# A change to a kernel

A Trainium2 kernel in raw Bass for eight cores. Each change is traced through the code before it is run; then its result is given, and at the end why.

## The inputs

From the reference program:

~~~python
kernel_name = 'mk_recurrent_d1_jaxref_1024_ae3cca'
def setup_inputs(seed: int = 0):
    np.random.seed(seed)
    _w = jnp.asarray
    def _L0_attn_setup():
        import jax, jax.numpy as jnp
        import numpy as np
        B_SZ, L, H, P = (4, 4096, 1024, 1024)
        R_MIN, R_MAX, MAX_PHASE = (0.0, 1.0, 6.28)
        key = jax.random.key(seed)
        ks = jax.random.split(key, 8)
        inputs = jax.random.normal(ks[0], (B_SZ, L, H), dtype=jnp.float32)
        u1 = jax.random.uniform(ks[1], (P,))
        nu = -0.5 * jnp.log(u1 * (R_MAX ** 2 - R_MIN ** 2) + R_MIN ** 2)
        nu_log = jnp.log(nu)
        u2 = jax.random.uniform(ks[2], (P,))
        theta_log = jnp.log(MAX_PHASE * u2)
        B_re = jax.random.normal(ks[3], (P, H)) * jnp.sqrt(0.5 / P)
        B_im = jax.random.normal(ks[4], (P, H)) * jnp.sqrt(0.5 / P)
        C_re = jax.random.normal(ks[5], (H, P)) * jnp.sqrt(1.0 / H)
        C_im = jax.random.normal(ks[6], (H, P)) * jnp.sqrt(1.0 / H)
        D = jax.random.normal(ks[7], (H,))
        diag_lambda = jnp.exp(-jnp.exp(nu_log) + 1j * jnp.exp(theta_log))
        gamma_log = jnp.log(jnp.sqrt(1.0 - jnp.abs(diag_lambda) ** 2))
        return {'inputs': inputs, 'nu_log': nu_log.astype(jnp.float32), 'theta_log': theta_log.astype(jnp.float32), 'B_re': B_re.astype(jnp.float32), 'B_im': B_im.astype(jnp.float32), 'C_re': C_re.astype(jnp.float32), 'C_im': C_im.astype(jnp.float32), 'D': D.astype(jnp.float32), 'gamma_log': gamma_log.astype(jnp.float32)}
    _L0_attn_in = _L0_attn_setup()
    def _L0_ffn_setup():
        import jax, jax.numpy as jnp
        import numpy as np
        HIDDEN = 1024
        INTER = 4096
        key = jax.random.key(seed)
        k1, k2, k3, k4, k5 = jax.random.split(key, 5)
        hidden_states = jax.random.normal(k1, (4, 2048, HIDDEN), dtype=jnp.float32)
        W1 = jax.random.normal(k2, (HIDDEN, INTER), dtype=jnp.float32) * (1.0 / np.sqrt(HIDDEN))
        b1 = jax.random.normal(k3, (INTER,), dtype=jnp.float32) * 0.02
        W2 = jax.random.normal(k4, (INTER, HIDDEN), dtype=jnp.float32) * (1.0 / np.sqrt(INTER))
        b2 = jax.random.normal(k5, (HIDDEN,), dtype=jnp.float32) * 0.02
        return {'hidden_states': hidden_states, 'W1': W1, 'b1': b1, 'W2': W2, 'b2': b2}
    _L0_ffn_in = _L0_ffn_setup()
    _d = {
        "L0_attn_inputs": _L0_attn_in["inputs"],
        "L0_attn_nu_log": _L0_attn_in["nu_log"],
        "L0_attn_theta_log": _L0_attn_in["theta_log"],
        "L0_attn_B_re": _L0_attn_in["B_re"],
        "L0_attn_B_im": _L0_attn_in["B_im"],
        "L0_attn_C_re": _L0_attn_in["C_re"],
        "L0_attn_C_im": _L0_attn_in["C_im"],
        "L0_attn_D": _L0_attn_in["D"],
        "L0_attn_gamma_log": _L0_attn_in["gamma_log"],
        "L0_ffn_W1": _L0_ffn_in["W1"],
        "L0_ffn_b1": _L0_ffn_in["b1"],
        "L0_ffn_W2": _L0_ffn_in["W2"],
        "L0_ffn_b2": _L0_ffn_in["b2"],
    }
    _x0 = _d["L0_attn_inputs"]
    _d["L0_attn_inputs"] = jax.random.normal(jax.random.fold_in(jax.random.key(seed), 1), (8, 8192, 1024), dtype=_x0.dtype)
    del _x0
    return _d
~~~

## The kernel

This version passes the check below. Parts that the changes do not touch are left out, as marked.

~~~python
import numpy as np
from contextlib import ExitStack
import concourse.bass as bass
import concourse.mybir as mybir
from concourse.bass_utils import run_bass_kernel_spmd
F32 = mybir.dt.float32
BF16 = mybir.dt.bfloat16
AF = mybir.ActivationFunctionType
ALU = mybir.AluOpType
H = 1024
I = 4096
T = 8192
N = 512
# ... lines 14 to 16 left out
TB = N // 128
EPS = 1e-5
# ... lines 19 to 21 left out
K0 = 2
# ... lines 23 to 25 left out
FIRST = (ORDER + [("W2", _i) for _i in range(4)] + [("C", 0), ("C", 1)]
         + [("W2", _i) for _i in range(4, 8)] + [("C", 2), ("C", 3)])
NCH = len(FIRST)
PLACE = {c: i for i, c in enumerate(FIRST)}
# ... lines 30 to 36 stand in the diff
N_ALL = len(STEPS)
INDEX = {c: n for n, c in enumerate(STEPS)}
SLOTS = 6
GATE_SLOT = 6
SLOT, BEFORE = [], []
_free, _last = [0, 1, 2, GATE_SLOT], {}
for _n in range(N_ALL):
    if _n == N_COPY:
# ... lines 45 to 51 stand in the diff
    BEFORE.append(_last.get(_s))
    _last[_s] = _n
CASTS, LOADS, KEEPS, ORIGS = [], [], [], []
for _n in range(N_ALL):
    _b = BEFORE[_n]
    _c, _l, _k, _o = (CASTS[_b], LOADS[_b], KEEPS[_b], ORIGS[_b]) if _b is not None else (0, 0, 0, 0)
    CASTS.append(_c + (_n < NCH))
# ... lines 59 to 65 stand in the diff
OUTS = [(0, 0, 0), (0, 0, 1), (1, 1, 0), (1, 1, 1), (1, 0, 0), (1, 0, 1), (0, 1, 0), (0, 1, 1)]
P0, P1, P2, P3 = (4, 5), (6, 7), (0, 1), (2, 3)
OUT_BANK = [P0[0], P0[1], P2[0], P2[1], P3[0], P3[1], P1[0], P1[1]]
def build_program():
    nc = bass.Bass("TRN2", target_bir_lowering=False)
    x_d = nc.dram_tensor("x", [T, H], F32, kind="ExternalInput")
    w_d = nc.dram_tensor("w", [NCH, 128, 4096], F32, kind="ExternalInput")
    par_d = nc.dram_tensor("par", [128, 56], F32, kind="ExternalInput")
    dv_d = nc.dram_tensor("Dv", [H], F32, kind="ExternalInput")
# ... lines 75 to 80 stand in the diff
        return es.enter_context(nc.sbuf_tensor(name, shape, dtype))
    def sem(name):
        return es.enter_context(nc.semaphore(name))
# ... lines 84 to 92 left out
    xt = [sb(f"xt{i}", [128, TB * H], F32) for i in range(2)]
# ... lines 94 to 104 left out
    lnp = sb("lnp", [128, 16], F32)
    lnf = sb("lnf", [128, 16], F32)
    gmv = sb("gmv", [128, 8], F32)
    ident = sb("ident", [128, 128], BF16)
    vv = [vx[:, 2 * i * N:2 * (i + 1) * N] for i in range(4)]
    xn = vx
# ... lines 111 to 114 left out
    slots = ring + [gg.bitcast(BF16)]
    xT_of = [xT, ring[3]]
    xsr_of = [xsr, ring[4]]
    xsi_of = [xsi, ring[5]]
    xn_first = [vx, ring[4]]
    PS = es.enter_context(nc.psum_tensor("PS", [128, 4096], F32))
    def bk(b, n=1):
        return PS[:, b * 512:(b + n) * 512]
    d_par = sem("d_par")
    d_rows = sem("d_rows")
    d_x0 = [sem(f"d_x0_{i}") for i in range(TB)]
    d_x = [sem(f"d_x{i}") for i in range(2)]
    d_cast = [sem(f"d_cast{i}") for i in range(SLOTS + 1)]
    d_w = [sem(f"d_w{i}") for i in range(SLOTS)]
    d_keep = [sem(f"d_keep{i}") for i in range(SLOTS + 1)]
    d_sum = [sem(f"d_sum{i}") for i in range(SLOTS)]
# ... lines 131 to 136 stand in the diff
    t_p2 = sem("t_p2")
# ... lines 138 to 145 left out
    a_vv = sem("a_vv")
    a_h1 = sem("a_h1")
    a_sqrt = sem("a_sqrt")
    a_norm = sem("a_norm")
# ... lines 150 to 156 left out
    v_eps = sem("v_eps")
    v_ln = sem("v_ln")
# ... lines 159 to 162 left out
    v_out = sem("v_out")
    v_m5 = sem("v_m5")
    v_s = sem("v_s")
    v_piece = sem("v_piece")
# ... lines 167 to 171 left out
    sdp = ab[:, 32:48]
# ... lines 173 to 179 stand in the diff
    def xt_half(k, h):
        return bass.AP(xt[k % 2], h * 512, [[TB * H, 128], [H, TB], [1, 512]])
    def consumed(n):
# ... lines 183 to 189 stand in the diff
                return (t_p2, 4 * (i // 4) + i % 4 + 1) if i % 4 < 3 else (t_w2, 2 * i + 2)
# ... lines 191 to 200 left out
        return {M1: (t_m1, 4 * kk + second + 2), M2: (end, 8 * k + 2),
                M5: (t_m5, 4 * kk + second + 2), M6: (t_m6, 4 * kk + second + 2),
                M7: (end, 8 * k + 4), M4: (end, 8 * k + 6),
# ... lines 204 to 217 stand in the diff
        if kind == "W2":
# ... lines 219 to 222 left out
    def blocks_in(n, loc, count):
        at, step = block_place(*STEPS[n][1:])
        return bass.AP(wt_d.ap().tensor, at + loc * step, [[4096, 128], [step, count], [1, 1024]])
    def fast_source(kind, i):
        if kind == "V2":
            at = 2 * LOC[PRODUCTS[i // 2]] + i % 2
            made_of = [("W2", 4 * g + 2 * (i % 2) + q) for g in range(2) for q in range(2)]
        else:
            at = 14 + LOC[PRODUCTS[i]]
            made_of = [("C", 2 * g + q) for g in range(2) for q in range(2)]
        return bass.AP(wt_d.ap().tensor, at * 128 * 4096, [[4096, 128], [1, 4096]]), made_of
    def piece_rows(t, j):
        g, s, tb = j // 8, (j % 8) // 4, j % 4
        return bass.AP(t.ap().tensor, (s * N + tb * 128) * H + g * 256,
                       [[H, 128], [512, 2], [1, 256]])
    def piece_tile(j):
        if j in (4, 5):
            return yy[:, (j - 4) * 512:(j - 3) * 512]
        if j < 8:
            return vxf[:, (j % 6) * 512:(j % 6 + 1) * 512]
        return xt[1][:, (j - 8) * 512:(j - 7) * 512]
    def halves(ap):
        return ap.rearrange("p (a b) -> p a b", a=2)
    def ended(k, bank):
        if k < K0:
            return 8 + bank + 1
# ... lines 249 to 255 stand in the diff
                if BEFORE[n] < NCH:
                    eng.wait_ge(*kept(BEFORE[n]))
        def keep(n):
            eng.wait_ge(*landed(n))
# ... lines 260 to 272 stand in the diff
            if kind in ("V2", "VC"):
                src, made_of = fast_source(kind, i)
                for c in made_of:
                    eng.wait_ge(*kept(INDEX[(0,) + c]))
            else:
                src = copy_of((kind, i))
                eng.wait_ge(*kept(INDEX[(0, kind, i)]))
            eng.dma_start(ring[SLOT[n]][:, :], src).then_inc(d_w[SLOT[n]], 16)
        for tb in range(TB):
            eng.dma_start(xt[0][:, tb * H:(tb + 1) * H],
                          bass.AP(x_d.ap().tensor, tb * 128 * H, [[H, 128], [1, H]])
                          ).then_inc(d_x0[tb], 16)
# ... lines 285 to 311 stand in the diff
                eng.dma_start(out_rows(k - 1, 0), xt_half(k - 1, 0)).then_inc(d_out[0], 16)
            if c == 7 and k > K0:
                eng.wait_ge(v_out, 8 * k)
                eng.dma_start(out_rows(k - 1, 1), xt_half(k - 1, 1)).then_inc(d_out[1], 16)
# ... lines 316 to 322 stand in the diff
                eng.dma_start(xt[(k + 1) % 2][:, :], x_rows(k + 1)
                              ).then_inc(d_x[(k + 1) % 2], 16)
        k = NSTEP - 1
        for j, (b, h, q) in enumerate(OUTS):
            tb = 2 * b + q
            eng.wait_ge(v_out, 8 * k + j + 1)
            eng.dma_start(bass.AP(out_d.ap().tensor, (k * N + tb * 128) * H + h * 512,
                                  [[H, 128], [1, 512]]),
                          xt[k % 2][:, tb * H + h * 512:tb * H + (h + 1) * 512]
                          ).then_inc(d_out[h], 16)
        eng.wait_ge(d_rows, 32)
# ... lines 334 to 340 stand in the diff
                eng.wait_ge(t_w1, 64)
# ... lines 342 to 381 stand in the diff
            eng.wait_ge(*landed(n))
            return slots[SLOT[n]]
        def transposes(k, c):
            b = xT_bank(k, c)
            src = xn_first[k] if k < K0 else xn
            if k >= K0:
                if c >= 2:
                    eng.wait_ge(a_xT, 8 * k + c - 1)
                else:
                    eng.wait_ge(v_c, ended(k - 1, b))
# ... lines 392 to 398 stand in the diff
                                  ident[:, :], start=True, stop=True)
            inst.then_inc(t_xT, 1)
        def bu_first():
# ... lines 402 to 404 left out
            for kc in range(CH):
                eng.wait_ge(a_xT, kc + 1)
                for comp in range(2):
                    inst = eng.matmul(bk(comp), w[:, comp * 1024 + kc * 128:
# ... lines 409 to 413 left out
            inst.then_inc(t_bu, 1)
        def bu_of(w, mi, p, right):
            for comp in range(2):
                for kc in range(CH):
                    o = mi * 2048 + comp * 1024 + kc * 128
                    inst = eng.matmul(bk(2 * (p % 2) + comp), w[:, o:o + 128],
                                      right[:, kc * N:(kc + 1) * N],
                                      start=(kc == 0), stop=(kc == CH - 1))
            inst.then_inc(t_bu, 1)
        def h1_of(w, ml, p, right):
            for kc in range(CH):
                o = ml * 1024 + kc * 128
                inst = eng.matmul(bk(4 + p % 4), w[:, o:o + 128],
                                  right[:, kc * N:(kc + 1) * N],
# ... lines 428 to 441 stand in the diff
                eng.wait_ge(a_h1, p - 3)
# ... lines 443 to 456 stand in the diff
            bu_pair(0, 1)
# ... lines 458 to 464 stand in the diff
                    for s in range(2):
                        for ml in range(4):
                            w1_pair(s, ch, ml)
            eng.wait_ge(a_vv, 16)
            eng.wait_ge(a_h1, 64)
# ... lines 470 to 472 left out
        def w2_pair(g):
            for q in range(4):
                w = chunk(0, "W2", 4 * g + q)
                for s in range(2):
                    for tb in range(TB):
                        b = 4 * s + tb
                        if q == 0 and g == 1:
# ... lines 480 to 486 stand in the diff
                if q < 3:
                    inst.then_inc(t_p2, 1)
        def cx_pair(g):
            if g == 0:
                eng.wait_ge(v_xs, 16)
            for q in range(2):
                w = chunk(0, "C", 2 * g + q)
                for s in range(2):
                    for tb in range(TB):
                        b = 4 * s + tb
                        if q == 0:
                            eng.wait_ge(v_f, 8 * g + b + 1)
# ... lines 499 to 505 stand in the diff
                            inst.then_inc(t_c, 1)
                        if (g, q, s) == (1, 1, 1):
                            if tb == 0:
                                eng.wait_ge(a_norm, TB * (K0 + 1))
                            transposes(K0, 2 * tb)
                            transposes(K0, 2 * tb + 1)
                if q == 0:
                    inst.then_inc(t_p2, 1)
        def bu(k, i):
            w = chunk(k, "B", i)
            for mi in range(2):
                m = 2 * i + mi
                if m >= 2:
                    eng.wait_ge(a_vv, 8 * k + m - 1)
# ... lines 520 to 522 left out
        def w1(k, i):
            w = chunk(k, "W1", i)
            for ml in range(4):
                mi = 4 * i + ml
                if mi >= 4:
                    eng.wait_ge(a_h1, 32 * k + mi - 3)
                else:
                    eng.wait_ge(v_c, ended(k - 1, 4 + mi))
# ... lines 531 to 537 left out
        def w2_fast(k):
            kk = k - K0
            def block(p, q, half, w, left, bank, start):
# ... lines 541 to 545 left out
                if half == 0 and q == 1:
                    inst.then_inc(t_vc, 1)
                return inst
            for half in range(2):
                w = chunk(k, "V2", 2 * M1 + half)
                for q in range(2):
                    eng.wait_ge(a_h1, 32 * k + 29 + q)
                    inst = block(M1, q, half, w, lambda j, q: a11(h1, 0, j, q), P0[q], True)
                    if half == 1:
                        inst.then_inc(t_m1, 1)
            for half in range(2):
                w = chunk(k, "V2", 2 * M2 + half)
                for q in range(2):
                    eng.wait_ge(a_h1, 32 * (k + 1))
# ... lines 560 to 652 left out
        eng.wait_ge(a_norm, TB)
# ... lines 654 to 682 left out
    def m5_view(q):
        return bass.AP(h1f, (24 + 4 * q) * 256 + 128, [[8192, 128], [256, 4], [1, 128]])
    def quarters(ap):
# ... lines 686 to 697 stand in the diff
                    eng.wait_ge(d_op[j], 16)
            for tb in range(TB):
                o = 8 * (k % 2) + tb
# ... lines 701 to 718 stand in the diff
            if k == K0 and c == 0:
                eng.wait_ge(v_out, 8)
# ... lines 721 to 725 left out
        def evict_vv(k, m):
            eng.wait_ge(t_bu, 8 * k + m + 1)
            if 8 * k + m >= 4:
                eng.wait_ge(v_u, 8 * k + m - 3)
            eng.activation(vv[m % 4], bk(2 * (m % 2), 2), AF.Identity,
                           scale=gam_t[:, m:m + 1]).then_inc(a_vv, 1)
        def evict_h1(k, mi):
            eng.wait_ge(t_w1, 32 * k + mi + 1)
            if k == K0 and mi == 16:
                eng.wait_ge(v_out, 16)
            if k > K0 and mi in (0, 4, 8, 12):
                eng.wait_ge(v_out, 8 * (k - 1) + {0: 3, 4: 4, 8: 7, 12: 8}[mi])
            eng.activation(h1[:, mi * N:(mi + 1) * N], bk(4 + mi % 4), AF.Relu,
                           bias=b1[:, mi:mi + 1]).then_inc(a_h1, 1)
        def evict_pair_vv(p):
            m = FIRST_BU[p][1]
            eng.wait_ge(t_bu, p + 1)
            if p >= 4:
                eng.wait_ge(v_u, p - 3)
            eng.activation(vv[p % 4], bk(2 * (p % 2), 2), AF.Identity,
                           scale=gam_t[:, m:m + 1]).then_inc(a_vv, 1)
        def evict_pair_h1(p):
            s, mi = FIRST_H1[p]
            eng.wait_ge(t_w1, p + 1)
            if s == 1:
                eng.wait_ge(a_norm, 2 * TB)
# ... lines 752 to 757 stand in the diff
            elif j < 6:
                eng.wait_ge(v_xs, 16)
            elif j < 8:
                eng.wait_ge(d_op[j - 6], 16)
            else:
                eng.wait_ge(t_w2, 16)
            eng.dma_start(halves(piece_tile(j)), piece_rows(x_d, j)).then_inc(d_xp[j % 8], 16)
# ... lines 765 to 768 left out
        def skip_pair(j):
            p = 8 * ((j % 8) // 4) + j % 4
            if j == 0:
                eng.wait_ge(v_xs, 16)
            if j >= 4:
                eng.wait_ge(v_out, j - 3)
            eng.wait_ge(d_xp[j % 8], 16 * (j // 8 + 1))
            eng.activation(pq[:, (j % 4) * 512:(j % 4 + 1) * 512], piece_tile(j), AF.Identity,
                           scale=lnf[:, p:p + 1], bias=lnf[:, p + 4:p + 5]).then_inc(a_d, 1)
        def first_pass():
            for c in range(CH):
# ... lines 780 to 817 stand in the diff
                gate_pair(j)
            for j in range(8, 16):
                load_piece(j)
# ... lines 821 to 829 left out
        def copy(src, dst):
            eng.activation(bk(dst), bk(src), AF.Identity).then_inc(a_cp, 1)
# ... lines 832 to 835 left out
        def skip_norm(k, j):
# ... lines 837 to 842 left out
            else:
                eng.wait_ge(v_out, 8 * k + j - 4 + 1)
# ... lines 845 to 847 left out
        def w2_fast(k):
            kk = k - K0
            eng.wait_ge(a_h1, 32 * (k + 1))
# ... lines 851 to 857 left out
            eng.wait_ge(a_vv, 8 * (k + 1))
# ... lines 859 to 873 left out
        def c_fast(k):
# ... lines 875 to 883 left out
            for q in range(2):
                eng.wait_ge(t_m5, 4 * kk + 2 + q + 1)
                eng.activation(m5_view(q), quarters(bk(P3[q])), AF.Identity).then_inc(a_m5, 1)
# ... lines 887 to 905 left out
# ... lines 906 to 919 stand in the diff
# ... lines 920 to 928 left out
    def vector_program(eng):
        count = {}
        def mark(inst, sem_=v_seq):
            count[sem_.name] = count.get(sem_.name, 0) + 1
            inst.then_inc(sem_, 1)
            return sem_, count[sem_.name]
        def view(t, off, dims):
            return bass.AP(t, off, dims)
        def mv(tb):
            return gmv[:, 2 * tb:2 * tb + 2]
        def ln_stats(k):
            eng.wait_ge(*x_landed(k))
            for tb in range(TB):
                for j in range(2):
                    done = mark(eng.bn_stats(st[:, tb * 12 + 6 * j:tb * 12 + 6 * j + 6],
                                             xt[k % 2][:, tb * H + 512 * j:tb * H + 512 * j + 512]))
            o = 8 * (k % 2)
            eng.wait_ge(*done)
# ... lines 947 to 978 stand in the diff
            rnd = tiny8[:, :]
            eng.wait_ge(a_tab, 4)
            t = mark(eng.tensor_scalar(rnd, th, 1.0 / TWO_PI, None, ALU.mult))
# ... lines 982 to 1037 left out
        def state(m, p, xr, xi):
# ... lines 1039 to 1046 left out
            eng.wait_ge(a_vv, p + 1)
# ... lines 1048 to 1065 left out
            mark(eng.scalar_tensor_tensor(carry[:, 2 * m:2 * m + 2], e, c512[:, m:m + 1], tiny[:, :],
# ... lines 1067 to 1073 stand in the diff
            mark(eng.tensor_tensor(xr[:, m * N:(m + 1) * N], P1[:, 0:N], P2[:, 0:N], ALU.subtract))
# ... lines 1075 to 1079 left out
        def skip_pair(j):
            d = pq[:, (j % 4) * 512:(j % 4 + 1) * 512]
            if j == 0:
                eng.wait_ge(d_rows, 32)
            eng.wait_ge(a_d, j + 1)
            t = mark(eng.tensor_tensor(halves(d), halves(d), row_half(d_rep, j), ALU.mult))
            eng.wait_ge(*t)
        def gate_pair(j):
            if j == 0:
                eng.wait_ge(*kept(max(n for n in range(NCH) if SLOT[n] == GATE_SLOT)))
# ... lines 1090 to 1092 left out
        def combine_pair(j):
# ... lines 1094 to 1099 left out
            t = mark(eng.tensor_tensor(d, d, gate_tile(j), ALU.mult))
            eng.wait_ge(*t)
# ... lines 1102 to 1110 stand in the diff
            eng.wait_ge(*t)
            t = mark(eng.tensor_tensor(b22, b22, b11, ALU.subtract))
            eng.wait_ge(*t)
            mark(eng.tensor_tensor(b21, b21, b22, ALU.subtract), v_piece)
        def tiles(t, row, off, n):
            return view(t, off, [[row, 128], [N, n], [1, 128]])
        def h_sums_early(k):
            eng.wait_ge(a_h1, 32 * (k + 1))
# ... lines 1119 to 1209 left out
        def gate_view(j):
# ... lines 1211 to 1228 stand in the diff
            sums(16)
# ... lines 1230 to 1252 left out
        def step_end_fast(k):
# ... lines 1254 to 1287 left out
            combine_fast(k, 6)
# ... lines 1289 to 1303 stand in the diff
            for m in range(CH):
# ... lines 1305 to 1314 left out
def lay_out(B_re, B_im, C_re, C_im, W1, W2):
# ... lines 1316 to 1324 stand in the diff
           L0_attn_B_im, L0_attn_C_re, L0_attn_C_im, L0_attn_D,
           L0_attn_gamma_log, L0_ffn_W1, L0_ffn_b1, L0_ffn_W2, L0_ffn_b2):
    def f32(a):
        return np.ascontiguousarray(np.asarray(a, dtype=np.float32))
    x = f32(L0_attn_inputs)
    columns = [f32(a).reshape(-1, 128).T for a in
# ... lines 1331 to 1345 left out
~~~

## The check

Each version is built for the chip and then run in the instruction-level simulator with its race detector on. The run must end, and the outputs must be finite and agree with the reference within bounds. A version can fail by a data race, a semaphore race, a deadlock, NaN or inf, wrong values, a read of memory that it has not written, or a refusal by the build. The simulator fills memory that was never written with NaN and refuses most reads of bytes that still belong to an earlier tile.

## Change 1, to the kernel above

~~~diff
--- before.py
+++ after.py
@@ -30,7 +30,7 @@
 N_COPY = len(ORDER)
 PRODUCTS = ["b11", "b21", "t1", "t2", "t3", "t4", "b22"]
 M1, M2, M5, M6, M7, M4, M3 = range(7)
-LOC = {"b11": 0, "b21": 1, "b22": 2, "t1": 3, "t4": 4, "t3": 5, "t2": 6}
+LOC = {"b11": 0, "b21": 1, "b22": 2, "t1": 3, "t4": 4, "t2": 5, "t3": 6}
 FAST_ORDER = ORDER + [("V2", _i) for _i in range(14)] + [("VC", _i) for _i in range(7)]
 STEPS = [(0, kind, i) for kind, i in FIRST] + [(k, kind, i) for k in range(K0, NSTEP)
                                                for kind, i in FAST_ORDER]
@@ -45,7 +45,7 @@
         _free.remove(GATE_SLOT)
         _free.append(3)
     if _n == NCH:
-        _free += [4, 5]
+        _free[3:3] = [4, 5]
     _s = _free.pop(0)
     _free.append(_s)
     SLOT.append(_s)
@@ -59,7 +59,9 @@
     LOADS.append(_l + (_n >= NCH))
     KEEPS.append(_k + (_n < N_COPY))
     ORIGS.append(_o + (N_COPY <= _n < NCH))
-FIRST_BU = [(s, 2 * i + mi) for i in range(4) for s in range(2) for mi in range(2)]
+PRE_FROM = NCH - 4
+FIRST_BU = ([(s, m) for s in range(2) for m in range(4)]
+            + [(s, 2 * i + mi) for i in range(2, 4) for s in range(2) for mi in range(2)])
 FIRST_W1 = ([(0, 0), (0, 1), (1, 0), (1, 1)]
             + [(s, ch) for ch in range(2, 8) for s in range(2)])
 FIRST_H1 = [(s, 4 * ch + ml) for s, ch in FIRST_W1 for ml in range(4)]
@@ -75,6 +77,7 @@
     b2_d = nc.dram_tensor("b2", [H], F32, kind="ExternalInput")
     out_d = nc.dram_tensor("out", [T, H], F32, kind="ExternalOutput")
     wb_d = nc.dram_tensor("wb", [N_COPY, 128, 4096], BF16, kind="Internal")
+    pre_d = nc.dram_tensor("pre", [4, 128, 1024], BF16, kind="Internal")
     wt_d = nc.dram_tensor("wt", [21, 128, 4096], BF16, kind="Internal")
     es = ExitStack()
     def sb(name, shape, dtype):
@@ -131,6 +134,8 @@
     d_orig = [sem(f"d_orig{i}") for i in range(SLOTS)]
     d_xp = [sem(f"d_xp{i}") for i in range(8)]
     d_op = [sem(f"d_op{i}") for i in range(8)]
+    d_oq = [sem(f"d_oq{i}") for i in range(8)]
+    d_pre = [sem(f"d_pre{i}") for i in range(4)]
     d_out = [sem(f"d_out{i}") for i in range(2)]
     t_bu = sem("t_bu")
     t_w1 = sem("t_w1")
@@ -173,7 +178,7 @@
     def x_rows(k):
         return bass.AP(x_d.ap().tensor, k * N * H, [[H, 128], [128 * H, TB], [1, H]])
     def x_landed(k):
-        return d_x[k % 2], 16 * ((k + 1) // 2)
+        return d_x[k % 2], 16 * (k // 2)
     def out_rows(k, h):
         return bass.AP(out_d.ap().tensor, k * N * H + h * 512,
                        [[H, 128], [128 * H, TB], [1, 512]])
@@ -183,7 +188,7 @@
         k, kind, i = STEPS[n]
         if n < NCH:
             if kind == "B":
-                return t_bu, 4 * i + 4
+                return t_bu, 6 + 2 * i if i < 2 else 4 * i + 4
             if kind == "W1":
                 return t_w1, 12 + 4 * i if i < 2 else 8 * i + 8
             if kind == "W2":
@@ -204,14 +209,14 @@
                 M3: (end, 8 * k + 8)}[i // 2 if kind == "V2" else i]
     def landed(n):
         if n < NCH:
-            return d_cast[SLOT[n]], 16 * CASTS[n]
+            return d_cast[SLOT[n]], 16 * CASTS[n] + 16 * (n >= PRE_FROM)
         return d_w[SLOT[n]], 16 * LOADS[n]
     def kept(n):
         if n >= N_COPY:
             return d_sum[SLOT[n]], 16 * ORIGS[n]
         return d_keep[SLOT[n]], 16 * KEEPS[n]
     def orig_kept(n):
-        return d_orig[SLOT[n]], 32 * ORIGS[n]
+        return d_orig[SLOT[n]], 16 * ORIGS[n]
     def copy_of(c):
         return bass.AP(wb_d.ap().tensor, PLACE[c] * 128 * 4096, [[4096, 128], [1, 4096]])
     def block_place(kind, i):
@@ -249,7 +254,7 @@
         return 8 * k + OUT_BANK.index(bank) + 1
     def sync_program(eng):
         def slot_free(n):
-            if n == NCH + 4:
+            if n == NCH + 3:
                 eng.wait_ge(t_c, 16)
             if BEFORE[n] is not None:
                 eng.wait_ge(*consumed(BEFORE[n]))
@@ -260,13 +265,12 @@
             eng.dma_start(copy_of(STEPS[n][1:]), slots[SLOT[n]][:, :]).then_inc(d_keep[SLOT[n]], 16)
         def keep_blocks(n):
             eng.wait_ge(*landed(n))
-            eng.dma_start(blocks_in(n, 0, 2), slots[SLOT[n]][:, 0:2048].rearrange(
-                "p (a b) -> p a b", a=2)).then_inc(d_orig[SLOT[n]], 16)
-            eng.dma_start(blocks_in(n, 2, 1), slots[SLOT[n]][:, 3072:4096].rearrange(
-                "p (a b) -> p a b", a=1)).then_inc(d_orig[SLOT[n]], 16)
-        def store_piece(j):
-            eng.wait_ge(v_out, j + 1)
-            eng.dma_start(piece_rows(out_d, j), halves(piece_tile(j))).then_inc(d_op[j % 8], 16)
+            eng.dma_start(blocks_in(n, 0, 3), slots[SLOT[n]][:, 0:3072].rearrange(
+                "p (a b) -> p a b", a=3)).then_inc(d_orig[SLOT[n]], 16)
+        def keep_sums(n):
+            eng.wait_ge(v_piece, n - N_COPY + 1)
+            eng.dma_start(blocks_in(n, 3, 4), slots[SLOT[n]][:, :].rearrange(
+                "p (a b) -> p a b", a=4)).then_inc(d_sum[SLOT[n]], 16)
         def load(n):
             k, kind, i = STEPS[n]
             slot_free(n)
@@ -285,27 +289,40 @@
             if tb == 0:
                 eng.dma_start(par[:, :], par_d.ap()).then_inc(d_par, 16)
         eng.wait_ge(*landed(0))
-        eng.dma_start(xt[1][:, :], x_rows(1)).then_inc(d_x[1], 16)
-        eng.wait_ge(d_x[1], 16)
+        for tb in range(TB):
+            eng.dma_start(xt[1][:, tb * H:(tb + 1) * H],
+                          bass.AP(x_d.ap().tensor, (N + tb * 128) * H, [[H, 128], [1, H]])
+                          ).then_inc(d_x0[tb], 16)
+        eng.wait_ge(*landed(3))
         for n in range(N_COPY):
             keep(n)
-        for n in range(N_COPY, 19):
+        for n in range(N_COPY, N_COPY + 4):
             keep_blocks(n)
-        for j in range(8):
-            store_piece(j)
-        keep_blocks(19)
-        keep_blocks(20)
+        keep_sums(12)
+        keep_sums(13)
+        keep_blocks(16)
+        keep_sums(14)
+        keep_blocks(17)
+        for n in (15, 16):
+            keep_sums(n)
+            keep_blocks(n + 3)
+        keep_sums(17)
+        keep_sums(18)
         eng.wait_ge(t_p2, 6)
         eng.dma_start(xt[0][:, :], x_rows(2)).then_inc(d_x[0], 16)
-        keep_blocks(21)
-        keep_blocks(22)
-        keep_blocks(23)
-        for n in range(NCH, N_ALL):
+        keep_sums(19)
+        keep_sums(20)
+        keep_sums(21)
+        load(24)
+        load(25)
+        keep_sums(22)
+        load(26)
+        load(27)
+        load(28)
+        keep_sums(23)
+        for n in range(NCH + 5, N_ALL):
             k, kind, i = STEPS[n]
             c = n - INDEX[(k, "B", 0)]
-            if n == NCH + 2:
-                for j in range(8, 16):
-                    store_piece(j)
             load(n)
             if c == 6 and k > K0:
                 eng.wait_ge(v_out, 8 * (k - 1) + 6)
@@ -316,7 +333,7 @@
             if c == 9 and k < NSTEP - 1:
                 if k == K0:
                     for j in range(8):
-                        eng.wait_ge(d_op[j], 32)
+                        eng.wait_ge(d_oq[j], 16)
                 else:
                     for h in range(2):
                         eng.wait_ge(d_out[h], 16 * (k - K0))
@@ -334,7 +351,8 @@
         for h in range(2):
             eng.wait_ge(d_out[h], 16 * (NSTEP - 1 - K0 + TB))
         for j in range(8):
-            eng.wait_ge(d_op[j], 32)
+            eng.wait_ge(d_op[j], 16)
+            eng.wait_ge(d_oq[j], 16)
     def gpsimd_program(eng):
         def cast(n):
             if n == N_COPY + 3:
@@ -342,40 +360,58 @@
             if BEFORE[n] is not None:
                 eng.wait_ge(*consumed(BEFORE[n]))
                 eng.wait_ge(*kept(BEFORE[n]))
+            if n >= PRE_FROM:
+                i = n - PRE_FROM
+                eng.wait_ge(d_pre[i], 32)
+                eng.dma_start(slots[SLOT[n]][:, 0:3072].rearrange("p (a b) -> p a b", a=3),
+                              blocks_in(n, 0, 3)).then_inc(d_cast[SLOT[n]], 16)
+                eng.dma_start(slots[SLOT[n]][:, 3072:4096],
+                              bass.AP(pre_d.ap().tensor, i * 128 * 1024, [[1024, 128], [1, 1024]])
+                              ).then_inc(d_cast[SLOT[n]], 16)
+                return
             eng.dma_start(slots[SLOT[n]][:, :],
                           bass.AP(w_d.ap().tensor, PLACE[STEPS[n][1:]] * 128 * 4096,
                                   [[4096, 128], [1, 4096]])
                           ).then_inc(d_cast[SLOT[n]], 16)
-        def keep_sums(n):
-            eng.wait_ge(v_piece, n - N_COPY + 1)
-            eng.dma_start(blocks_in(n, 3, 4), slots[SLOT[n]][:, :].rearrange(
-                "p (a b) -> p a b", a=4)).then_inc(d_sum[SLOT[n]], 16)
+        def pre_cast(n):
+            i = n - PRE_FROM
+            at = n * 128 * 4096
+            eng.dma_start(blocks_in(n, 0, 3), bass.AP(w_d.ap().tensor, at,
+                                                      [[4096, 128], [1024, 3], [1, 1024]])
+                          ).then_inc(d_pre[i], 16)
+            eng.dma_start(bass.AP(pre_d.ap().tensor, i * 128 * 1024, [[1024, 128], [1, 1024]]),
+                          bass.AP(w_d.ap().tensor, at + 3072, [[4096, 128], [1, 1024]])
+                          ).then_inc(d_pre[i], 16)
+        def store_piece(j):
+            eng.wait_ge(v_out, j + 1)
+            eng.dma_start(piece_rows(out_d, j), halves(piece_tile(j))).then_inc(d_oq[j % 8], 16)
         eng.memset(pq[:, 0:128], 1.0).then_inc(p_id, 1)
         eng.wait_ge(p_id, 1)
         eng.affine_select(pq[:, 128:256], pq[:, 0:128], [[1, 128]], ALU.is_equal, 0.0,
                           base=0, channel_multiplier=-1).then_inc(p_id, 1)
         eng.wait_ge(d_x0[1], 16)
-        for n in range(16):
-            if n == 2:
-                eng.wait_ge(d_x[1], 16)
+        for n in range(NCH):
+            if n == 3:
+                eng.wait_ge(d_x0[TB - 1], 32)
             cast(n)
+            if n in (4, 6, 8, 10):
+                pre_cast(PRE_FROM + n // 2 - 2)
             if n == 8:
                 for dst, src in ((d_rep, dv_d), (b2_rep, b2_d)):
                     eng.dma_start(dst[:, :], bass.AP(src.ap().tensor, 0, [[0, 128], [1, H]])
                                   ).then_inc(d_rows, 16)
-        for n in range(12, 20):
-            keep_sums(n)
-            cast(n + 4)
-        for n in range(20, 24):
-            keep_sums(n)
+        for j in range(8, 16):
+            store_piece(j)
     def xT_bank(k, c):
         if k > K0:
             return P0[c % 2]
         if k == K0:
             return P2[c % 2]
-        return c % 4 + (4 if k == 0 else 0)
+        return c % 4 + 4
     def columns(w, j):
         return bass.AP(w, j * 256, [[4096, 128], [2048, 2], [1, 256]])
+    def first_columns(w, j):
+        return bass.AP(w, j * 256, [[4096, 128], [3072 if j < 4 else 1024, 2], [1, 256]])
     def tensor_program(eng):
         def chunk(k, kind, i):
             n = INDEX[(k, kind, i)]
@@ -392,7 +428,7 @@
             elif c >= 4:
                 eng.wait_ge(a_xT, 8 * k + c - 3)
             elif k == 1:
-                eng.wait_ge(a_vv, 2)
+                eng.wait_ge(a_h1, 5 + c)
             for tb in range(TB):
                 inst = eng.matmul(bk(b)[:, tb * 128:(tb + 1) * 128],
                                   src[:, tb * H + c * 128:tb * H + (c + 1) * 128],
@@ -428,14 +464,14 @@
                                   start=(kc == 0), stop=(kc == CH - 1))
             inst.then_inc(t_w1, 1)
         def bu_pair(i, s):
-            w = chunk(0, "B", i)
             for mi in range(2):
-                p = 4 * i + 2 * s + mi
-                if p == 0:
-                    continue
-                if p >= 2:
-                    eng.wait_ge(a_vv, p - 1)
-                bu_of(w, mi, p, xT_of[s])
+                bu_one(s, 2 * i + mi)
+        def bu_one(s, m):
+            p = FIRST_BU.index((s, m))
+            w = chunk(0, "B", m // 2)
+            if p >= 2:
+                eng.wait_ge(a_vv, p - 1)
+            bu_of(w, m % 2, p, xT_of[s])
         def w1_pair(s, i, ml):
             p = FIRST_H1.index((s, 4 * i + ml))
             if p >= 4:
@@ -443,14 +479,15 @@
             h1_of(chunk(0, "W1", i), ml, p, xT_of[s])
         def first_pass():
             bu_first()
-            bu_pair(0, 0)
+            bu_one(0, 1)
             for i in range(2):
                 for ml in range(4):
-                    if (i, ml) == (1, 3):
-                        eng.wait_ge(a_norm, 2 * TB)
-                        for c in range(4):
-                            transposes(1, c)
                     w1_pair(0, i, ml)
+            bu_one(0, 2)
+            eng.wait_ge(a_norm, 2 * TB)
+            for c in range(4):
+                transposes(1, c)
+            bu_one(0, 3)
             for c in range(4, CH):
                 transposes(1, c)
             eng.wait_ge(a_xT, 16)
@@ -458,7 +495,12 @@
             for i in range(2):
                 for ml in range(4):
                     w1_pair(1, i, ml)
-            for i in range(1, 4):
+            bu_pair(1, 1)
+            for ch in (2, 3):
+                for s in range(2):
+                    for ml in range(4):
+                        w1_pair(s, ch, ml)
+            for i in range(2, 4):
                 bu_pair(i, 0)
                 bu_pair(i, 1)
                 for ch in (2 * i, 2 * i + 1):
@@ -480,7 +522,7 @@
                             eng.wait_ge(v_c, b + 1)
                         for j in range(8):
                             inst = eng.matmul(bk(b), h1_tile(s, 4 * q + j % 4 + 16 * (j // 4), tb),
-                                              columns(w, j), start=(q == 0 and j == 0),
+                                              first_columns(w, j), start=(q == 0 and j == 0),
                                               stop=(q == 3 and j == 7), skip_group_check=True)
                         if q == 3:
                             inst.then_inc(t_w2, 1)
@@ -499,7 +541,7 @@
                         for j in range(8):
                             xs = (xsr_of if j < 4 else xsi_of)[s]
                             o = (4 * q + j % 4) * N + tb * 128
-                            inst = eng.matmul(bk(b), xs[:, o:o + 128], columns(w, j),
+                            inst = eng.matmul(bk(b), xs[:, o:o + 128], first_columns(w, j),
                                               start=(q == 0 and j == 0),
                                               stop=(q == 1 and j == 7), skip_group_check=True)
                         if q == 1:
@@ -686,12 +728,11 @@
         return ap.rearrange("p (a b) -> p a b", a=4)
     def scalar_program(eng):
         def ln_root(k):
-            eng.wait_ge(v_eps, k + TB)
-            t = lnf if k < K0 else lnp
-            eng.activation(t[:, 8 * (k % 2):8 * (k % 2) + 4], t[:, 8 * (k % 2):8 * (k % 2) + 4],
-                           AF.Sqrt).then_inc(a_sqrt, 1)
+            o = 8 * (k % 2)
+            eng.wait_ge(v_eps, k - K0 + 1 + 2 * TB)
+            eng.activation(lnp[:, o:o + 4], lnp[:, o:o + 4], AF.Sqrt).then_inc(a_sqrt, 1)
         def norm(k):
-            eng.wait_ge(v_ln, k + TB)
+            eng.wait_ge(v_ln, k - K0 + 1 + 2 * TB)
             eng.wait_ge(v_u, 8 * k)
             if k == K0:
                 for j in (2, 3, 6, 7):
@@ -701,18 +742,15 @@
                 eng.activation(xn[:, tb * H:(tb + 1) * H], xt[k % 2][:, tb * H:(tb + 1) * H],
                                AF.Identity, scale=lnp[:, o:o + 1], bias=lnp[:, o + 4:o + 5]
                                ).then_inc(a_norm, 1)
-        def second_norm(tb):
-            eng.wait_ge(v_ln, 1 + TB)
-            eng.activation(xn_first[1][:, tb * H:(tb + 1) * H], xt[1][:, tb * H:(tb + 1) * H],
-                           AF.Identity, scale=lnf[:, 8 + tb:9 + tb], bias=lnf[:, 12 + tb:13 + tb]
-                           ).then_inc(a_norm, 1)
-        def first_root(tb):
-            eng.wait_ge(v_eps, tb + 1)
-            eng.activation(lnf[:, tb:tb + 1], lnf[:, tb:tb + 1], AF.Sqrt).then_inc(a_sqrt, 1)
-        def first_norm(tb):
-            eng.wait_ge(v_ln, tb + 1)
-            eng.activation(xn[:, tb * H:(tb + 1) * H], xt[0][:, tb * H:(tb + 1) * H],
-                           AF.Identity, scale=lnf[:, tb:tb + 1], bias=lnf[:, tb + 4:tb + 5]
+        def first_root(s, tb):
+            o = 8 * s + tb
+            eng.wait_ge(v_eps, s * TB + tb + 1)
+            eng.activation(lnf[:, o:o + 1], lnf[:, o:o + 1], AF.Sqrt).then_inc(a_sqrt, 1)
+        def first_norm(s, tb):
+            o = 8 * s + tb
+            eng.wait_ge(v_ln, s * TB + tb + 1)
+            eng.activation(xn_first[s][:, tb * H:(tb + 1) * H], xt[s][:, tb * H:(tb + 1) * H],
+                           AF.Identity, scale=lnf[:, o:o + 1], bias=lnf[:, o + 4:o + 5]
                            ).then_inc(a_norm, 1)
         def evict_xT(k, c):
             eng.wait_ge(t_xT, 8 * k + c + 1)
@@ -752,6 +790,9 @@
             t, o = h1_columns(s, mi)
             eng.activation(t[:, o:o + N], bk(4 + p % 4), AF.Relu,
                            bias=b1[:, mi:mi + 1]).then_inc(a_h1, 1)
+        def store_piece(j):
+            eng.wait_ge(v_out, j + 1)
+            eng.dma_start(piece_rows(out_d, j), halves(piece_tile(j))).then_inc(d_op[j % 8], 16)
         def load_piece(j):
             if j < 4:
                 eng.wait_ge(v_u, 16)
@@ -780,38 +821,49 @@
                 evict_xT(0, c)
             evict_pair_vv(0)
             evict_pair_vv(1)
-            for p in range(6):
+            for p in range(4):
                 evict_pair_h1(p)
-            ln_root(1)
-            second_norm(0)
-            second_norm(1)
-            evict_pair_h1(6)
-            second_norm(2)
-            second_norm(3)
+            for tb in range(TB):
+                evict_pair_h1(4 + tb)
+                first_root(1, tb)
+                if tb:
+                    first_norm(1, tb - 1)
+            evict_pair_vv(2)
+            first_norm(1, TB - 1)
             for c in range(4):
                 evict_xT(1, c)
-            evict_pair_h1(7)
+            evict_pair_vv(3)
             for c in range(4, CH):
                 evict_xT(1, c)
-            for i in range(4):
+            evict_pair_vv(4)
+            evict_pair_vv(5)
+            for p in range(8, 16):
+                evict_pair_h1(p)
+            evict_pair_vv(6)
+            evict_pair_vv(7)
+            for p in range(16, 32):
+                evict_pair_h1(p)
+            for i in range(2, 4):
                 for p in range(4 * i, 4 * i + 4):
-                    if p >= 2:
-                        evict_pair_vv(p)
+                    evict_pair_vv(p)
                 for p in range(16 * i, 16 * i + 16):
-                    if p >= 8:
-                        evict_pair_h1(p)
+                    evict_pair_h1(p)
             for j in range(6):
                 load_piece(j)
             for j in range(4):
                 skip_pair(j)
             for j in range(8):
                 gate_pair(j)
-            skip_pair(4)
-            skip_pair(5)
-            load_piece(6)
-            load_piece(7)
-            skip_pair(6)
-            skip_pair(7)
+            for j in range(2):
+                store_piece(j)
+                skip_pair(4 + j)
+            for j in range(2):
+                load_piece(6 + j)
+                store_piece(2 + j)
+            for j in range(2):
+                skip_pair(6 + j)
+            for j in range(4, 8):
+                store_piece(j)
             ln_root(K0)
             norm(K0)
             for j in range(8, 16):
@@ -906,14 +958,14 @@
         eng.activation(r_tab, nu, AF.Exp, scale=-1.0).then_inc(a_tab, 1)
         eng.activation(gam_t, gam, AF.Exp).then_inc(a_tab, 1)
         eng.activation(th, th, AF.Exp).then_inc(a_tab, 1)
-        first_root(0)
-        first_root(1)
-        first_norm(0)
-        first_root(2)
-        first_norm(1)
-        first_root(3)
-        first_norm(2)
-        first_norm(3)
+        first_root(0, 0)
+        first_root(0, 1)
+        first_norm(0, 0)
+        first_root(0, 2)
+        first_norm(0, 1)
+        first_root(0, 3)
+        first_norm(0, 2)
+        first_norm(0, 3)
         eng.wait_ge(v_tab, 3)
         eng.activation(lad[:, 8:16], ab[:, 48:56], AF.Sin).then_inc(a_tab, 1)
         eng.activation(lad[:, 0:8], ab[:, 56:64], AF.Sin).then_inc(a_tab, 1)
@@ -947,32 +999,31 @@
             for tb in range(TB):
                 agg = mark(eng.bn_aggr(mv(tb), st[:, tb * 12:tb * 12 + 12]))
             eng.wait_ge(*agg)
-            mark(eng.tensor_scalar((lnf if k < K0 else lnp)[:, o:o + 4],
-                                   view(gmv, 1, [[8, 128], [2, 4]]), EPS, None, ALU.add), v_eps)
+            mark(eng.tensor_scalar(lnp[:, o:o + 4], view(gmv, 1, [[8, 128], [2, 4]]), EPS, None, ALU.add), v_eps)
         def ln_finish(k):
             o = 8 * (k % 2)
-            p = lnf if k < K0 else lnp
-            eng.wait_ge(a_sqrt, k + TB)
-            t = mark(eng.reciprocal(p[:, o:o + 4], p[:, o:o + 4]))
-            eng.wait_ge(*t)
-            mark(eng.scalar_tensor_tensor(p[:, o + 4:o + 8], view(gmv, 0, [[8, 128], [2, 4]]),
-                                          -1.0, p[:, o:o + 4], ALU.mult, ALU.mult), v_ln)
-        def first_stats(tb):
-            eng.wait_ge(d_x0[tb], 16)
+            eng.wait_ge(a_sqrt, k - K0 + 1 + 2 * TB)
+            t = mark(eng.reciprocal(lnp[:, o:o + 4], lnp[:, o:o + 4]))
+            eng.wait_ge(*t)
+            mark(eng.scalar_tensor_tensor(lnp[:, o + 4:o + 8], view(gmv, 0, [[8, 128], [2, 4]]),
+                                          -1.0, lnp[:, o:o + 4], ALU.mult, ALU.mult), v_ln)
+        def first_stats(s, tb):
+            eng.wait_ge(d_x0[tb], 16 * (s + 1))
             for j in range(2):
                 t = mark(eng.bn_stats(st[:, tb * 12 + 6 * j:tb * 12 + 6 * j + 6],
-                                      xt[0][:, tb * H + 512 * j:tb * H + 512 * j + 512]))
+                                      xt[s][:, tb * H + 512 * j:tb * H + 512 * j + 512]))
             eng.wait_ge(*t)
             t = mark(eng.bn_aggr(mv(tb), st[:, tb * 12:tb * 12 + 12]))
             eng.wait_ge(*t)
-            mark(eng.tensor_scalar(lnf[:, tb:tb + 1], gmv[:, 2 * tb + 1:2 * tb + 2], EPS, None,
-                                   ALU.add), v_eps)
-        def first_finish(tb):
-            eng.wait_ge(a_sqrt, tb + 1)
-            t = mark(eng.reciprocal(lnf[:, tb:tb + 1], lnf[:, tb:tb + 1]))
-            eng.wait_ge(*t)
-            mark(eng.scalar_tensor_tensor(lnf[:, tb + 4:tb + 5], gmv[:, 2 * tb:2 * tb + 1],
-                                          -1.0, lnf[:, tb:tb + 1], ALU.mult, ALU.mult), v_ln)
+            mark(eng.tensor_scalar(lnf[:, 8 * s + tb:8 * s + tb + 1],
+                                   gmv[:, 2 * tb + 1:2 * tb + 2], EPS, None, ALU.add), v_eps)
+        def first_finish(s, tb):
+            o = 8 * s + tb
+            eng.wait_ge(a_sqrt, s * TB + tb + 1)
+            t = mark(eng.reciprocal(lnf[:, o:o + 1], lnf[:, o:o + 1]))
+            eng.wait_ge(*t)
+            mark(eng.scalar_tensor_tensor(lnf[:, o + 4:o + 5], gmv[:, 2 * tb:2 * tb + 1],
+                                          -1.0, lnf[:, o:o + 1], ALU.mult, ALU.mult), v_ln)
         def angles():
             wrap = ab[:, 48:56]
             cw = ab[:, 56:64]
@@ -1067,7 +1118,7 @@
                                           ALU.mult, ALU.add))
             q = mark(eng.tensor_tensor(p2, ys, ss, ALU.mult))
             eng.wait_ge(*q)
-            if p == 2:
+            if p == 4:
                 eng.wait_ge(t_xT, 16)
             if p >= 16 and m == 0:
                 eng.wait_ge(t_c, p)
@@ -1102,9 +1153,10 @@
             t = mark(eng.tensor_tensor(x, x, d, ALU.add), v_out)
             eng.wait_ge(*t)
         def sums(n):
-            b11, b21, b12, b22 = [slots[SLOT[n]][:, j * 1024:(j + 1) * 1024] for j in range(4)]
+            b11, b21, b22, b12 = [slots[SLOT[n]][:, j * 1024:(j + 1) * 1024] for j in range(4)]
             eng.wait_ge(*consumed(n))
-            eng.wait_ge(*orig_kept(n))
+            if n < PRE_FROM:
+                eng.wait_ge(*orig_kept(n))
             t = mark(eng.tensor_tensor(b11, b12, b11, ALU.subtract))
             eng.wait_ge(*t)
             t = mark(eng.tensor_tensor(b12, b22, b12, ALU.subtract))
@@ -1211,18 +1263,21 @@
             g = gg_fast(j)
             return g if OUTS[j][1] == 1 else quarters(g)
         def first_pass():
-            ln_stats(1)
             tables_high(0)
-            ln_finish(1)
+            first_stats(1, 0)
+            for tb in range(1, TB):
+                first_stats(1, tb)
+                first_finish(1, tb - 1)
+            first_finish(1, TB - 1)
             for p, (s, m) in enumerate(FIRST_BU):
                 state(m, p, xsr_of[s], xsi_of[s])
                 if p == 1:
                     tables_high(4)
             sums(12)
             sums(13)
-            sums(14)
             for j in range(4):
                 skip_pair(j)
+            sums(14)
             for j in range(8):
                 gate_pair(j)
             sums(15)
@@ -1289,15 +1344,15 @@
             combine_fast(k, 7)
         eng.wait_ge(p_id, 2)
         mark(eng.tensor_copy(ident[:, :], pq[:, 128:256]), v_tab)
-        first_stats(0)
-        first_stats(1)
-        first_finish(0)
-        first_stats(2)
-        first_finish(1)
-        first_stats(3)
-        first_finish(2)
+        first_stats(0, 0)
+        first_stats(0, 1)
+        first_finish(0, 0)
+        first_stats(0, 2)
+        first_finish(0, 1)
+        first_stats(0, 3)
+        first_finish(0, 2)
         angles()
-        first_finish(3)
+        first_finish(0, 3)
         tables()
         first_pass()
         for k in range(K0, NSTEP):
@@ -1316,9 +1371,11 @@
     b = np.stack([B_re, B_im]).reshape(2, 4, 2, 128, 8, 128).transpose(1, 5, 2, 0, 4, 3)
     b = b.reshape(4, 128, 4096)
     w1 = W1.reshape(8, 128, 8, 4, 128).transpose(2, 1, 3, 0, 4).reshape(8, 128, 4096)
-    w2 = W2.reshape(2, 4, 4, 128, 2, 2, 256).transpose(5, 1, 3, 4, 0, 2, 6).reshape(8, 128, 4096)
+    w2 = W2.reshape(2, 4, 4, 128, 2, 2, 256).transpose(5, 1, 3, 4, 0, 2, 6)
+    w2 = np.ascontiguousarray(w2).reshape(8, 128, 4, 1024)[:, :, [0, 1, 3, 2]].reshape(8, 128, 4096)
     c = np.stack([C_re, C_im]).reshape(2, 2, 2, 256, 2, 4, 128)
-    c = c.transpose(2, 4, 6, 1, 0, 5, 3).reshape(4, 128, 4096)
+    c = np.ascontiguousarray(c.transpose(2, 4, 6, 1, 0, 5, 3)).reshape(4, 128, 4, 1024)
+    c = c[:, :, [0, 1, 3, 2]].reshape(4, 128, 4096)
     of = {"B": b, "W1": w1, "W2": w2, "C": c}
     return np.ascontiguousarray(np.stack([of[kind][i] for kind, i in FIRST]))
 def kernel(L0_attn_inputs, L0_attn_nu_log, L0_attn_theta_log, L0_attn_B_re,
~~~

### Trace

1. The hunks, in order.
 - `LOC` swaps t2 and t3 (slots in `wt_d`). The ring order at NCH changes from appending 4, 5 to inserting them at index 3.
 - `PRE_FROM = NCH - 4`; `FIRST_BU` is reordered; `pre_d` is new DRAM; `d_oq` and `d_pre` are new semaphores.
 - `x_landed` count; `consumed` for B; `landed` +16 for n >= 20; `orig_kept` 32 to 16; `slot_free` special case NCH+4 to NCH+3.
 - Sync queue: `keep_blocks` is one DMA, `keep_sums` moves here, xt[1] loads per tb on `d_x0`, and stores move away.
 - GpSimd: pre-casts, the last four casts, stores 8..15.
 - PE: xT bank for k=1, `first_columns`, new first-pass order.
 - ACT: first norms for s=1, store pieces 0..7.
 - DVE: first_stats for s=1, `sums` naming. Host: blocks 2 and 3 swapped.

2. Block layout. The host permutation [0,1,3,2] gives b11, b21, b22, b12. `sums` unpacks in that order. The old kept blocks were 0, 1 and 3 into loc 0..2; now they are 0..2 contiguous, with the same meaning. `first_columns(w, j)`: j<4 starts at j*256 with stride 3072, so blocks 0 and 3 (b11, b12). For j>=4 the base is 1024+(j-4)*256 with stride 1024, so blocks 1 and 2 (b21, b22). Old `columns` gave blocks 0,2 and 1,3. These agree.

3. `LOC` swap. The sums end with four blocks in slots 0..3 of the tile, stored to loc 3..6. In `sums`, b12 moves from position 2 to 3 and b22 from 3 to 2. Old: position 2 (b12) at loc 5 = t3, position 3 (b22) at loc 6 = t2. New: position 2 (b22) at loc 5 = t2, position 3 at loc 6 = t3. Consistent.

4. Slots. NCH = 12+4+2+4+2 = 24 if ORDER has 4 B and 8 W1. `_free` starts [0,1,2,6]: n=0..11 take 0,1,2,6 three times. At n=12 `_free` is [0,1,2,6]; 6 leaves and 3 is appended: [0,1,2,3]. n=12..23 take 0,1,2,3 three times, so n=20..23 take 0..3. At n=24, `_free` = [0,1,2,4,5,3]: n=24:0, 25:1, 26:2, 27:4, 28:5, 29:3. The old NCH+4 was slot 5? Old order 0,1,2,3,4,5 put slot 4 at 28; new slot 4 is at 27 = NCH+3. The wait `t_c >= 16` moves with it. Slot 5 follows at 28 on the same queue. Closed.

5. `sums` order and BEFORE. Which `slot_free` for n=24: BEFORE = 20, consumed and kept (lines partly omitted: "if BEFORE[n] < NCH: wait kept"). kept(20) = d_sum[0], 16*ORIGS. Sync runs `keep_sums(20)` before `load(24)`. For 25, 26: BEFORE 21, 22; `keep_sums(21)` then load 24, 25, `keep_sums(22)`, load 26. n=27 and 28: BEFORE none (slots 4 and 5). n=29: BEFORE 23, whose `keep_sums` precedes. Order is deadlock-safe there.

6. `load(24)`.. is kind B or W1 with `copy_of`, waiting kept(INDEX) in wb: done early. Slots 4 and 5 hold xsr_of[1], xsi_of[1], read by C; slot 4 also xn_first[1]. `t_c >= 16` covers.

7. Sync-queue order against GpSimd casts. Cast n waits consumed(n-4) and kept(n-4). For n=16: kept(12) = d_sum, `keep_sums(12)` on sync after `keep_blocks(12..15)`. `keep_blocks(15)` needs cast 15, which needs kept(11) = d_keep, given earlier. `keep_blocks(16)` follows `keep_sums(13)`; cast 16 needs `keep_sums(12)`. Cast 17 needs `keep_sums(13)`, before `keep_blocks(17)`. `keep_blocks(18)` after `keep_sums(15)`; cast 18 needs 14. `keep_blocks(19)` after `keep_sums(16)`; cast 19 needs 15. Fine. n=20..23 have no `keep_blocks`; cast 20 needs `keep_sums(16)`, and `keep_sums(20)` needs v_piece >= 9.
 Could `t_p2 >= 6` before `keep_sums(19)` deadlock? consumed(W2 i): (t_p2, 4*(i//4)+i%4+1) for i%4<3. W2 0..2 give 1..3 in order, W2 3 is t_w2. C then: +1 for q==0, giving 4 at C0. W2 4..6 give 5, 6, 7. t_p2=6 means W2 5 consumed, which is n=19 (W2 4=18, 5=19). W2 4 needs cast 18 and the `v_c` marks. Sync waits before `keep_sums(19)`; no cycle, since PE up to n=19 needs no keep behind that wait. xt[0] there: pieces of s=0 for j<8 and group 1 pieces reside where; pieces are reloaded from x_d; xt[0] is read by first norm. Cast 22 (n=22) needs `keep_sums(18)`, earlier. Fine.

8. Pre-cast data. `pre_cast(n)` for n = 20..23 at n=4,6,8,10: index PRE_FROM + n//2 - 2 = 20,21,22,23. `at = n*128*4096` indexes w_d by FIRST position, and PLACE is that position: right. `blocks_in(n,0,3)` is the kept place in wt_d, so no `orig_kept` is needed. Two DMAs cast on GpSimd (SWDGE), legal; d_pre reaches 32 before the reads. Final load increments d_cast twice by 16, one slot each; landed = 16*CASTS+16, with CASTS of slot 0 counting earlier casts. Slots 0..2 get n=0,4,8,12,16,20: CASTS 6, so 7*16, correct. Slot 3: n=15,19,23.
 `t_w1`-style wait in cast: `if n == N_COPY + 3: wait t_w1, 64` for slot 3, unchanged. ORIGS counts all n in 12..23, so d_sum = 16*ORIGS matches one DMA per n; d_orig: `keep_blocks` for 12..19 with 16 each, ORIGS 1 and 2. Good.
 Two readers of the last tile: the `keep_sums` destination loc 3..6 does not overlap loc 0..2 if `block_place` is a block of stride; the swap keeps that.

9. WAR in `sums`: b11 is overwritten in place. For n<20 `orig_kept` guards the store. consumed(n) guards PE reads. For n >= 20, consumed includes PE, which waited on landed; DVE learns landing through PE. Fine.

10. `consumed` for B: t_bu in FIRST_BU order: (0,0),(0,1),(0,2),(0,3),(1,0..3), then i=2: (0,4),(0,5),(1,4),(1,5). B0 used by m 0,1; last is (1,1) at p=5, so 6. B1 last is (1,3), p=7, 8. Formula 6, 8. i=2: 12; i=3: 16. Right.

11. PE first-pass order against W1: t_w1 order (0,0),(0,1),(1,0),(1,1), then ch 2.. s: unchanged. PE: bu_first p=0, p=1, W1 p=0..7, bu p=2, transposes(1,0..3), bu p=3, transposes 4..7, bu_pair(0,1) p=4,5, W1 p=8..15, bu_pair(1,1) p=6,7, W1 ch 2,3 p=16..31, then i=2,3.
 Does GpSimd feed this? B1's position in ORDER is omitted, but casts recycle: W1 1 and B1 both live with B0 and W1 0 if ORDER begins B0, W1 0, W1 1, B1 (slots 0,1,2,6). `eng.wait_ge(*landed(3))` and the "n == 3" hold suggest any of the first four. If old ORDER was B0, W1_0, W1_1, B1, W1_2.. all four are resident. The old program needed B0, W1 0, W1 1 resident together, then B1, W1 2, W1 3, so that order is likely as the first four. Cast 4 (W1 2) needs B0 consumed, t_bu 6, and kept(0); B0 is consumed before W1 2 is used. Cast 5 is W1 3, after W1 0 (t_w1 12); PE reaches 12 before. Cast 6 (slot 2) after W1 1 at t_w1 16. Cast 7 (slot 6) after B1 at 8. No cycle.

12. ACT order against PE. evict xT0, vv 0, 1, h1 0..3, then h1 4..7 with roots, vv2, first_norm(1,3), evict_xT(1,0..3), vv3, xT(1,4..7), vv 4, 5, h1 8..15, vv 6, 7, h1 16..31. PE `transposes(1,c)`, c<4, waits `a_h1 >= 5+c`: bank 4+c last held h1 p=4+c, evicted as count 5+c. For c>=4 `a_xT` 8+c-3 frees the bank. ACT's vv2 needs only PE's p=2, issued before the `a_norm` 8 wait. No cycle. `ring[4]` is both xn of s=1 and xsr of s=1; the first s=1 state is now p=4, and `if p == 4: wait t_xT, 16` guards it.

13. Norm counters. s=1 marks v_eps, a_sqrt and v_ln 5..8; K0 waits k-K0+1+8 = 9, matching one mark. `x_landed(2)` = d_x[0] at 16, `x_landed(3)` = d_x[1] at 16: the k=1 load no longer uses d_x[1]. Consistent.

14. Stores. ACT stores 0..7 on d_op, GpSimd 8..15 on d_oq. `load_piece(6)` waits d_op[0] 16 after `store_piece(0)` issues. Reload of xt[1] waits all d_oq at 16. Closed.

15. `d_x0`. Sync issues four loads of xt[0] with `d_x0[tb]`, then `eng.wait_ge(*landed(0))`, then four loads of xt[1] adding 16 to the same `d_x0[tb]`. Does anything make the first load of tb complete before the second is issued? `landed(0)` comes from GpSimd's cast 0, preceded there by `wait_ge(d_x0[1], 16)` alone. So tb=1 is ordered. For tb=2 and 3 no wait stands between; DVE's `first_stats(0, tb)` wait of `d_x0[tb] >= 16` is not an ancestor of cast 0.
 The Trainium skill's DMA page says descriptors of two DMAs are not ordered across the 16 engines, and that two DMAs in flight sharing one semaphore can fill each other's count. So `d_x0[2] >= 16` can be met by a mix of xt[0] and xt[1] increments, with part of xt[0] still unread from HBM. The removed code used `d_x[1]`, a separate semaphore.

16. Weighing. Layout, slots, counts and queue orders close. The doubled `d_pre` and `d_cast` increments are awaited only at their totals. The open point is step 15: a wait for 16 that increments of a second, unordered DMA can meet, present on the static order whatever the timing. The likeliest result is a semaphore race on `d_x0`; the remaining chance of a pass is that same-queue issue order is accepted as order.

Verdict before the run: it fails with a semaphore race (chance of passing: 36 in 100).

### Result

The version failed with a semaphore race.

~~~text
SemaphoreRace: SP (I-153) increments semaphore 104:d_x0_2 from 16 to 32 and is not ordered after DVE (I-5638)'s wait for it >= 16, which can be met by SP (I-148) (incremented it to 16) and also by this update: on hardware the wait may pass after either.
~~~

## Trying a fix

Step 15 found this fault. On `d_x0_2`, SP I-148 is the `xt[0]` load that makes 16, SP I-153 the `xt[1]` load that makes 32, and DVE I-5638 the wait in `first_stats(0, 2)`. Nothing orders I-153 after I-148. Likewise for tb 3, so the wait belongs in the loop.

~~~diff
--- before.py
+++ after.py
@@ -291,4 +291,5 @@
         eng.wait_ge(*landed(0))
         for tb in range(TB):
+            eng.wait_ge(d_x0[tb], 16)
             eng.dma_start(xt[1][:, tb * H:(tb + 1) * H],
                           bass.AP(x_d.ap().tensor, (N + tb * 128) * H, [[H, 128], [1, H]])
~~~

SP now issues the second load of each `tb` only after the first has reached 16, so the increment to 32 follows the increments that DVE's wait counts. The first loads wait for nothing that follows them, so no cycle arises, and every total stays. The risk is a second fault behind this one, in the moved stores, the `keep_sums` order or a left-out wait; the printed counts close, so a pass is more likely. Chance of passing: 75 in 100.

The patched version deadlocked.

~~~text
DeadlockException: Deadlock detected!
simulate(): machine quiescent with 5 timeline(s) still parked — deadlock:
  Core 0: DVE waits for ACT, ACT waits for DVE.
  Core 0: DVE is stuck at I-6331 (EventSemaphore, just before kernel.py:1137): a_d (Sem189) is 6 and must be >= 7. ACT I-2963 (Activation, kernel.py:818) would add 1, but comes 4 instructions after I-2959, where ACT is stuck; 121 more instructions would add to it.
  Core 0: ACT is stuck at I-2959 (EventSemaphore, just before kernel.py:796): v_out (Sem198) is 3 and must be >= 4. DVE I-6340 (TensorTensor, kernel.py:1154) would add 1, but comes 9 instructions after I-6331, where DVE is stuck; 124 more instructions would add to it.
[cut]
~~~

### A second try, on top of the first

The race on `d_x0_2` is gone, and a second fault that it hid now shows, a deadlock. DVE at I-6331 needs `a_d >= 7`, so ACT's `skip_pair(6)`, I-2963. ACT stands at I-2959, waiting for `v_out >= 4`: that is `store_piece(3)`, four instructions earlier. `v_out` is 3, and the fourth mark, I-6340, comes nine instructions after DVE's wait, so DVE takes skip 6 before it combines piece 3. Change 1 put both `store_piece(2 + j)` calls before both `skip_pair(6 + j)` calls. A repair can let `skip_pair(6)` precede `store_piece(3)`. Pairing them as for pieces 4 and 5 does so: `store_piece(2)` and `skip_pair(6)` both wait for 3, `store_piece(3)` and `skip_pair(7)` both for 4. The message is cut; it ends before the other parked engines.

~~~diff
--- before.py
+++ after.py
@@ -861,6 +861,6 @@
             for j in range(2):
                 load_piece(6 + j)
+            for j in range(2):
                 store_piece(2 + j)
-            for j in range(2):
                 skip_pair(6 + j)
             for j in range(4, 8):
~~~

Every store now waits for no more of `v_out` than the skip behind it, so DVE gets `a_d` 7 and marks `v_out` 4, after which `store_piece(3)` and `skip_pair(7)` run. `load_piece(7)` needs only `d_op[1]`, from a store already issued. Stores 4 to 7 still precede `ln_root(K0)`; its statistics likely follow the eighth combine, since `t_p2` 6 needs the `v_c` marks. A hidden race in left-out lines remains the risk. Chance of passing: 77 in 100.

The patched version passed the check.

The run confirms both patches together, not on a chip. The wait cures the race but gives up an overlap: each `xt[1]` load now waits for the `xt[0]` load of its `tb`, where a semaphore of its own would not need that. "Every store now waits for no more" is true of stores 0 to 4 only; stores 5 to 7 need 6 to 8 and `skip_pair(8)` 5. That the statistics follow the eighth combine was guessed at left-out lines.

## Why change 1 failed

An increment that a wait did not count is safe if it is ordered after the wait, or after the increments that the wait counted. Here it was ordered after neither; the patch supplies the second order. Before the change each group of loads had its own semaphores.

The second rule: an engine may not wait for a mark that another engine gives only after work queued behind that wait. Before the change these stores stood on the SP queue, so the Scalar queue reached `skip_pair(6)` without needing the fourth `v_out` mark.

The Trainium skill's DMA page says a DMA's 16 increments come from engines finishing separately, and that two DMAs in flight on one semaphore can fill each other's count. On a chip the wait could pass with part of `xt[0]` stale, although the delay of cast 0 makes this unlikely; not run.

The trace in hindsight. The verdict was right. Step 15 decided it: it named `d_x0`, the missing wait for tb=2 and 3, and the mixed count. The recounts hold: slots 0,1,2,4,5,3 from n=24, `7*16` for the cast of n=20, `t_p2` 6 at W2 5, B counts 6, 8, 12, 16, `a_h1` 5+c.

Step 7 is false in a detail. n=15 is the first use of slot 3, so cast 15 has no `BEFORE` and waits for `t_w1` at 64, not for kept(11), which belongs to slot 6; no cycle follows from this. And `xt[0]` is read by `first_stats(0, tb)` on the Vector engine and, as `h1` of s=1, by PE, as well as by the first norm. Step 11 rested on the left-out `ORDER` by inference, and step 6's `t_c` lines are only partly printed. The result settles step 16's doubt: issue order on SP alone orders the second load after neither the Vector wait nor the completion of the first load.

The trace named no second fault, and step 14's "Closed" is false. It checked that `load_piece(6)` follows `store_piece(0)`, but not whether the `v_out` waits of the moved stores hold back the skips behind them. The first try's run showed that they do, and the patched version reorders them.

To carry over. When a change makes a second group of DMAs raise semaphores that a first group already uses, check for each one that the second increment is ordered after every wait on the lower count, on whichever engine that wait stands, or after the increments which that wait counts. When it moves a wait to another queue, check what stands behind it there: the awaited engine may need that work first.
